# A change to a kernel

A Trainium2 kernel in raw Bass. Each change is traced through the code before it is run; then its result is given, and at the end why.

## The inputs

From the reference program:

~~~python
kernel_name = 'mk_seq_postln_d1_jaxref_r8_f908d2'
_drawn_inputs = setup_inputs
def setup_inputs(seed: int=0):
    np.random.seed(seed)
    _w = jnp.asarray
    def _L0_attn_setup():
        import jax, jax.numpy as jnp
        import numpy as np
        B, S, H, N, D = (2, 256, 128, 16, 64)
        PAD = -30000.0
        key = jax.random.key(seed)
        kx, kqkv, kout, krpe = jax.random.split(key, 4)
        x = jax.random.normal(kx, (B, S, H), jnp.float32)
        qkv = jax.random.normal(kqkv, (H, 3, N, D), jnp.float32) * H ** (-0.5)
        out_w = jax.random.normal(kout, (N, D, H), jnp.float32) * (N * D) ** (-0.5)
        rpe_bias = jax.random.normal(krpe, (N, S), jnp.float32) * 0.02
        return {'x': x, 'qkv': qkv, 'out_w': out_w, 'rpe_bias': rpe_bias}
    _L0_attn_in = _L0_attn_setup()
    def _L0_ffn_setup():
        import jax, jax.numpy as jnp
        import numpy as np
        DIM = 128
        def _reference_tuple_inner(x, W_r, W_k, W_v, mu_r, mu_k):
            B, T, C = x.shape
            x_prev = jnp.concatenate([jnp.zeros((B, 1, C), x.dtype), x[:, :-1, :]], axis=1)
            xr = mu_r * x + (1.0 - mu_r) * x_prev
            xk = mu_k * x + (1.0 - mu_k) * x_prev
            r = jax.nn.sigmoid(jnp.einsum('btc,dc->btd', xr, W_r))
            k = jnp.einsum('btc,dc->btd', xk, W_k)
            k_act = jnp.square(jax.nn.relu(k))
            out = r * jnp.einsum('btc,dc->btd', k_act, W_v)
            new_state = x[:, -1, :]
            return (out, new_state)
        key = jax.random.key(seed)
        ks = jax.random.split(key, 6)
        B, T, C = (8, 256, DIM)
        x = jax.random.normal(ks[0], (B, T, C), dtype=jnp.float32)
        s = 1.0 / np.sqrt(C)
        W_r = jax.random.uniform(ks[1], (C, C), jnp.float32, -s, s)
        W_k = jax.random.uniform(ks[2], (C, C), jnp.float32, -s, s)
        W_v = jax.random.uniform(ks[3], (C, C), jnp.float32, -s, s)
        mu_r = jax.random.uniform(ks[4], (C,), jnp.float32)
        mu_k = jax.random.uniform(ks[5], (C,), jnp.float32)
        return {'x': x, 'W_r': W_r, 'W_k': W_k, 'W_v': W_v, 'mu_r': mu_r, 'mu_k': mu_k}
    _L0_ffn_in = _L0_ffn_setup()
    _d = {'L0_attn_x': _L0_attn_in['x'], 'L0_attn_qkv': _L0_attn_in['qkv'], 'L0_attn_out_w': _L0_attn_in['out_w'], 'L0_attn_rpe_bias': _L0_attn_in['rpe_bias'], 'L0_ffn_W_r': _L0_ffn_in['W_r'], 'L0_ffn_W_k': _L0_ffn_in['W_k'], 'L0_ffn_W_v': _L0_ffn_in['W_v'], 'L0_ffn_mu_r': _L0_ffn_in['mu_r'], 'L0_ffn_mu_k': _L0_ffn_in['mu_k']}
    _x0 = _d['L0_attn_x']
    _d['L0_attn_x'] = jax.random.normal(jax.random.fold_in(jax.random.key(seed), 1), (4, 1024, 128), dtype=_x0.dtype)
    del _x0
    return _d
def setup_inputs(seed=0):
    import zlib
    import numpy as np
    out = dict(_drawn_inputs(seed))
    spreads = {}
    factors = {'L0_attn_rpe_bias': 6.542, 'L0_ffn_W_r': 3.161, 'L0_ffn_mu_r': 6.247}
    for name, (base, spread) in spreads.items():
        noise = np.random.default_rng([zlib.crc32(name.encode()), seed]).standard_normal(out[name].shape)
        drawn = base * np.exp(spread * noise) if base else spread * noise
        out[name] = jnp.asarray(drawn.astype(out[name].dtype))
    for name, factor in factors.items():
        out[name] = (out[name] * factor).astype(out[name].dtype)
    return out
~~~

## The kernel

This version passes the check below. Parts that the changes do not touch are left out, as marked.

~~~python
import concourse.bass as bass
from concourse import mybir
from contextlib import ExitStack
F32 = mybir.dt.float32
F32R = mybir.dt.float32r
ALU = mybir.AluOpType
ACT = mybir.ActivationFunctionType
BATCH, SEQ, C = 4, 1024, 128
HEADS, D, SPAN = 16, 64, 256
P = 128
PAIRS = HEADS // 2
PAIR_STEPS = BATCH * PAIRS
TILES = SEQ // P
GROUP = 4
NEAR = SPAN + P
FAR = SEQ - NEAR
MASKED = 30000.0
EPS = 1e-5
SCALE = -(D ** -0.5)
ROWS = [(h, i) for g in range(TILES // GROUP) for h in range(2) for i in range(GROUP * g, GROUP * g + GROUP)]
NROWS = len(ROWS)
LEAD = 5
PSLOTS = 8
def bank_list():
    out = []
    for r, (_, i) in enumerate(ROWS):
        for b0 in range(0, i + 1, 4):
            out.append((r, b0, min(4, i + 1 - b0)))
# ... lines 29 to 41 stand in the diff
CH = 13
def build(nc, x, qkv, out_w, rpe, w_r, w_k, w_v, mu_r, mu_k, out):
    seq_d = nc.dram_tensor("bias_by_distance", (HEADS, P, 4 * P), F32, kind="Internal").ap()
    toeplitz = bass.AP(seq_d.tensor, P - 1, [[P * 4 * P, HEADS], [4 * P - 1, P], [1, NEAR]])
    mix_d = nc.dram_tensor("mix_transposed", (PAIR_STEPS, P, SEQ), F32, kind="Internal").ap()
    xt_d = nc.dram_tensor("x_transposed", (BATCH, P, SEQ), F32, kind="Internal").ap()
    x_tiles = x.rearrange("b (t p) c -> p (b t) c", p=P)
# ... lines 49 to 52 left out
    with ExitStack() as ctx:
        def sb(name, shape, dt=F32):
            return ctx.enter_context(nc.sbuf_tensor(name, shape, dt))
        def ps(name, shape):
            return ctx.enter_context(nc.psum_tensor(name, shape, F32))
        def sem(name):
            return ctx.enter_context(nc.semaphore(name))
        ident = sb("ident", [P, P])
        wo = sb("wo", [P, PAIRS, C])
        w_t = sb("w_t", [P, 3, C])
        mu = sb("mu", [P, 4])
        eps = sb("eps", [P, 1])
        x_cur = sb("x_cur", [P, SEQ])
        w_cur = sb("w_cur", [P, 3, P])
        q_hi, q_lo, k_hi, k_lo = (sb(n, [P, SEQ], F32R) for n in ("q_hi", "q_lo", "k_hi", "k_lo"))
        v_new = sb("v_new", [P, 2, TILES, P])
        q_st = [sb(f"q_st{h}", [P, SEQ], F32R) for h in range(2)]
        kh_st = [sb(f"kh_st{h}", [P, SEQ], F32R) for h in range(2)]
        kl_st = [sb(f"kl_st{h}", [P, SEQ], F32R) for h in range(2)]
        v_cur = sb("v_cur", [P, TILES, P])
        table = sb("table", [P, 2, SEQ])
        prob = sb("prob", [P, PSLOTS, SEQ])
        low = sb("low", [P, NROWS])
        total = sb("total", [P, NROWS])
# ... lines 77 to 83 stand in the diff
        o_tile = sb("o_tile", [P, C])
        x1 = sb("x1", [P, C])
        x1_t = sb("x1_t", [P, 1 + SEQ])
        shift = sb("shift", [P, 2, P])
        xr_t = sb("xr_t", [P, P])
        xk_t = sb("xk_t", [P, P])
        gate1, k_act, y2 = xr_t, xk_t, y1
        y3, gate = shift[:, 0, :], shift[:, 1, :]
        stats = sb("stats", [P, 2, 6])
# ... lines 93 to 98 stand in the diff
        upper = pt[1][0][:, 0:2, :]
        w_raw = pt[1][1][:, 0, 0:3 * C].rearrange("p (a c) -> p a c", a=3)
        seq_sb = pt[0][0][0:HEADS, 2, :]
        ps_s = [ps(f"ps_s{k}", [P, SEQ]) for k in range(2)]
        ps_t = [ps(f"ps_t{k}", [P, 4 * P]) for k in range(2)]
        ps_o = ps("ps_o", [P, GROUP * P])
        ps_m = ps("ps_m", [P, 4 * P])
        s_in_x, s_in_w, s_in_rpe, s_in_mu = sem("in_x"), sem("in_w"), sem("in_rpe"), sem("in_mu")
        s_const = sem("const")
        s_zero = sem("zero")
        s_setup_t = sem("setup_transposed")
        s_xt = sem("xt_copied")
        s_wt = sem("wt_copied")
        s_rpe_t = sem("rpe_t")
        s_seq_mm = sem("seq_matmul")
        s_seq = sem("seq_ready")
        s_seq_dram = sem("seq_in_dram")
        s_xt_dram = sem("xt_in_dram")
        s_mu = sem("mu_ready")
        s_load = sem("pair_loaded")
        s_proj = sem("projected")
        s_hi = sem("hi_ready")
        s_lo = sem("lo_ready")
        s_v = sem("v_ready")
        s_stack = [sem(f"stacked{h}") for h in range(2)]
        s_table = [sem(f"table{h}") for h in range(2)]
        s_vcur = sem("v_cur_loaded")
        s_score = sem("scored")
        s_biased = sem("biased")
        s_exp = sem("exped")
        s_inv = sem("inverted")
        s_norm = sem("normalised")
        s_tr = sem("transposed")
        s_ev = [sem("evacuated_dve"), sem("evacuated_act")]
        s_pv = sem("mixed")
        s_o = sem("mix_evacuated")
        s_mix_d = [sem(f"mix_in_dram{g}") for g in range(2)]
        s_xres, s_mixt = sem("x_res_loaded"), sem("mix_tile_loaded")
        s_e1, s_e4, s_e6, s_e8 = sem("out_projected"), sem("x1_transposed"), sem("rk_projected"), sem("v_projected")
        s_chain = sem("tile_chain")
        s_ln = sem("log_var")
        s_rstd = sem("rstd_ready")
        s_x1t = sem("x1_t_ready")
# ... lines 142 to 150 stand in the diff
            before_tiles()
# ... lines 152 to 160 stand in the diff
            return [(n + 1, slot + LEAD - NROWS)] if more else []
        block = ctx.enter_context(nc.Block())
        @block.sync
        def _(sp):
            sp.dma_start(x_in[:, 0:TILES, :], x_tiles[:, 0:TILES, :]).then_inc(s_in_x, 16)
            sp.dma_start(rpe_in, rpe).then_inc(s_in_rpe, 16)
            sp.dma_start(w_cur[:, :, :], qkv_pairs[0, :, :, :]).then_inc(s_load, 16)
            sp.dma_start(x_in[:, TILES:, :], x_tiles[:, TILES:, :]).then_inc(s_in_x, 16)
            for n, w in enumerate((w_r, w_k, w_v)):
                sp.dma_start(w_raw[:, n, :], w).then_inc(s_in_w, 16)
            sp.dma_start(wo[:, :, :], wo_pairs).then_inc(s_in_w, 16)
            for n, m in enumerate((mu_r, mu_k)):
                sp.dma_start(mu[:, n:n + 1], m.rearrange("(c a) -> c a", a=1)).then_inc(s_in_mu, 16)
            sp.wait_ge(s_xt, 1)
            sp.dma_start(x_cur[:, :], x_t[:, 0:SEQ]).then_inc(s_load, 16)
# ... lines 176 to 183 left out
            def stack(h):
                own = slice(D * h, D * h + D)
                for dst, top, bottom in ((q_st[h], q_hi, q_lo), (kh_st[h], k_hi, k_hi), (kl_st[h], k_lo, k_lo)):
                    sp.dma_start(dst[0:D, :].bitcast(F32), top[own, :].bitcast(F32)).then_inc(s_stack[h], 16)
                    sp.dma_start(dst[D:P, :].bitcast(F32), bottom[own, :].bitcast(F32)).then_inc(s_stack[h], 16)
            sp.wait_ge(s_lo, 4)
            stack(0)
            stack(1)
# ... lines 192 to 198 stand in the diff
                sp.wait_ge(s_proj, NPROJ * m)
                lone(sp)
                sp.dma_start(w_cur[:, :, :], qkv_pairs[bass.ds(m % PAIRS, 1), :, :, :]).then_inc(s_load, 16)
                sp.dma_start(x_cur[:, :], xt_d[bass.ds(m // PAIRS % BATCH, 1), :, :]).then_inc(s_load, 16)
            def store_mix(n, g):
                sp.wait_ge(s_o, 2 * n + g + 2)
# ... lines 205 to 216 stand in the diff
                sp.dma_start(mix_tile[:, :, :], tiles[bass.ds(e // TILES, 1), bass.ds(e % TILES, 1), :, :, :])\
                    .then_inc(s_mixt, 16)
            def tile_store(n):
                sp.wait_ge(s_chain, CH * (n - TILE_LAG) + 2 * CH)
                lone(sp)
                sp.dma_start(out_rows[bass.ds((n - TILE_LAG) * P, P), :], o_tile[:, :]).then_inc(s_store, 16)
            def restack(n, h):
                rows = NROWS - GROUP * (1 - h)
                sp.wait_ge(s_score, NROWS * n + rows)
                stack(h)
                sp.wait_ge(s_biased, NROWS * n + rows + 2)
                lone(sp)
                sp.dma_start(table[:, h, FAR:],
# ... lines 230 to 236 stand in the diff
                    sp.dma_start(v_cur[:, :, :], v_new[:, bass.ds(n % 2, 1), :, :]).then_inc(s_vcur, 16)
                if more:
                    sp.wait_ge(s_lo, 4 * n + 8)
                    lone(sp)
                    restack(n, 0)
# ... lines 242 to 260 stand in the diff
            pool.wait_ge(s_const, 1)
            pool.affine_select(out=ident[:, :], in_=ident[:, :], compare_op=ALU.not_equal, fill=1.0, base=0,
                               pattern=[[-1, P]], channel_multiplier=1).then_inc(s_const, 1)
            pool.memset(upper, 1.0).then_inc(s_const, 1)
            pool.wait_ge(s_const, 3)
            pool.affine_select(out=upper, in_=upper, compare_op=ALU.is_gt, fill=0.0, base=-(NEAR - 1),
                               pattern=[[P, 2], [1, 4 * P]], channel_multiplier=1).then_inc(s_const, 1)
            pool.memset(table[:, :, 0:FAR], 0.0).then_inc(s_zero, 1)
            pool.memset(x1_t[:, 0:1], 0.0).then_inc(s_zero, 1)
            pool.memset(eps[:, :], EPS).then_inc(s_zero, 1)
            def normalise(n, r):
                width = P * (ROWS[r][1] + 1)
                pool.wait_ge(s_inv, NROWS * n + r + 1)
                row = prob[:, r % PSLOTS, 0:width]
                nc.gpsimd.tensor_tensor(row, row, inv[:, r:r + 1].broadcast_to([P, width]), ALU.mult)\
                    .then_inc(s_norm, 1)
# ... lines 277 to 282 stand in the diff
            for g in range(BATCH):
                act.wait_ge(s_setup_t, g + 1)
                nc.scalar.activation(x_t[:, SEQ * g:SEQ * g + SEQ], ps_s[g % 2][:, :], ACT.Copy).then_inc(s_xt, 1)
            def project(m, c):
                if c == 0 and not (isinstance(m, int) and m == 0):
                    for h in range(2):
                        act.wait_ge(s_stack[h], 96 * m)
                act.wait_ge(s_proj, NPROJ * m + c + 1)
                if c < 4:
                    dst, scale = (q_hi, SCALE) if c < 2 else (k_hi, 1.0)
                    half = slice(512 * (c % 2), 512 * (c % 2) + 512)
                    nc.scalar.activation(dst[:, half], ps_m[:, :], ACT.Copy, scale=scale).then_inc(s_hi, 1)
                else:
# ... lines 296 to 299 left out
                    nc.scalar.activation(v_new[:, bass.ds(m % 2, 1), half, :], ps_m[:, :].rearrange("p (a t d) -> p a t d", a=1, d=P),
                                         ACT.Copy).then_inc(s_v, 1)
            def exps(n, r):
                width = P * (ROWS[r][1] + 1)
                act.wait_ge(s_biased, NROWS * n + r + 3)
# ... lines 305 to 307 left out
            def evacuate(n, k):
# ... lines 309 to 312 left out
                act.wait_ge(s_tr, NBANKS * (n + 1) + k + 1)
                nc.scalar.activation(pt[h][g][:, b0:b0 + nb, P * (i % GROUP):P * (i % GROUP) + P],
                                     ps_t[1][:, 0:nb * P].rearrange("p (b s) -> p b s", s=P),
                                     ACT.Copy).then_inc(s_ev[1], 1)
            def tile_step(n, slot):
                e = n - TILE_LAG
                for which, at in ((0, LN1_RSTD), (1, LN2_RSTD)):
                    if slot == at:
                        act.wait_ge(s_chain, CH * (e + 1) + (3 if which == 0 else 12))
                        nc.scalar.activation(lnv[:, which:which + 1], mv[:, which, 1:2], ACT.Ln,
                                             bias=eps[:, 0:1]).then_inc(s_ln, 1)
                        act.wait_ge(s_ln, 2 * e + which + 1)
                        nc.scalar.activation(rstd[:, which:which + 1], lnv[:, which:which + 1], ACT.Exp,
                                             scale=-0.5).then_inc(s_rstd, 1)
                if slot == X1_T:
                    act.wait_ge(s_e4, e + 1)
                    lone(act)
                    nc.scalar.activation(x1_t[:, bass.ds(1 + (n - TILE_LAG) % TILES * P, P)], ps_m[:, 0:P], ACT.Copy)\
                        .then_inc(s_x1t, 1)
                if slot == RK_PROJ:
                    act.wait_ge(s_e6, e + 1)
                    nc.scalar.activation(gate, ps_m[:, 0:P], ACT.Exp, scale=-1.0)
                    nc.scalar.activation(k_act[:, :], ps_m[:, P:2 * P], ACT.Relu).then_inc(s_sig, 1)
            for c in range(NPROJ):
                project(0, c)
            act.wait_ge(s_zero, 3)
# ... lines 339 to 346 stand in the diff
                    for row in rows_ahead(n, more, slot):
                        exps(*row)
                    for k in range(1, NBANKS, 2):
                        if BANKS[k][0] == slot:
# ... lines 351 to 360 stand in the diff
            dve.sem_inc(s_ev[0], 1)
            dve.sem_inc(s_ev[1], 1)
            dve.sem_inc(s_o, 1)
            dve.sem_inc(s_chain, CH)
            dve.sem_inc(s_store, 16)
            dve.sem_inc(s_mix_d[0], 16)
            dve.sem_inc(s_mix_d[1], 16)
            dve.wait_ge(s_in_mu, 32)
            nc.vector.tensor_scalar(mu[:, 2:4], mu[:, 0:2], -1.0, 1.0, ALU.mult, ALU.add).then_inc(s_mu, 1)
            nc.vector.memset(seq_sb[:, NEAR:], MASKED).then_inc(s_seq, 1)
            dve.wait_ge(s_rpe_t, 1)
            nc.vector.tensor_copy(rpe_t, ps_t[0][:, 0:2 * HEADS].rearrange("p (a n) -> p a n", a=2)).then_inc(s_rpe_t, 1)
            dve.wait_ge(s_seq_mm, 1)
            nc.vector.tensor_copy(seq_sb[:, 0:NEAR], ps_t[1][0:HEADS, 0:NEAR]).then_inc(s_seq, 1)
            dve.wait_ge(s_wt, 1)
            nc.vector.tensor_copy(w_t[:, :, :], ps_o[:, 0:3 * P].rearrange("p (a n) -> p a n", a=3)).then_inc(s_wt, 1)
            def project(m, c):
                dve.wait_ge(s_hi, 4 * m + c + 1)
                hi, lo, scale = (q_hi, q_lo, SCALE) if c < 2 else (k_hi, k_lo, 1.0)
# ... lines 380 to 383 left out
            def bias(n, r):
# ... lines 385 to 389 left out
                dve.wait_ge(s_tr, NBANKS * (n if before > r else n + 1) + sum(b[0] <= before for b in BANKS))
                dve.wait_ge(s_score, NROWS * n + r + 1)
                lone(dve)
                nc.vector.tensor_tensor_reduce(prob[:, r % PSLOTS, 0:width], ps_s[r % 2][:, 0:width],
                                               table[:, h, SEQ - width:], 1.0, 3.0e38, ALU.add, ALU.min,
                                               low[:, r:r + 1]).then_inc(s_biased, 1)
            def invert(n, r):
                dve.wait_ge(s_exp, NROWS * n + r + 1)
# ... lines 398 to 406 left out
            def store_mix(n, g):
                dve.wait_ge(s_pv, 2 * n + g + 3)
                dve.wait_ge(s_mix_d[g], 16 * n + 16)
                nc.vector.tensor_copy(mix_sb[g][:, :], ps_o[:, :]).then_inc(s_o, 1)
            def tile_step(n, slot):
# ... lines 412 to 422 left out
                if slot == LN1:
                    dve.wait_ge(s_rstd, 2 * e + 1)
                    nc.vector.tensor_scalar(x1[:, :], y1[:, :], mv[:, 0, 0:1], rstd[:, 0:1],
                                            ALU.subtract, ALU.mult).then_inc(s_chain, 1)
                if slot == SHIFT:
                    dve.wait_ge(s_x1t, e + 1)
                    for a, dst in enumerate((xr_t, xk_t)):
                        ins = nc.vector.tensor_scalar(shift[:, a, :], x1_t[:, bass.ds((n - TILE_LAG) % TILES * P, P)],
# ... lines 431 to 433 left out
                    for a, dst in enumerate((xr_t, xk_t)):
                        ins = nc.vector.scalar_tensor_tensor(out=dst[:, :], in0=x1_t[:, bass.ds(1 + (n - TILE_LAG) % TILES * P, P)],
                                                             scalar=mu[:, a:a + 1], in1=shift[:, a, :],
                                                             op0=ALU.mult, op1=ALU.add)
                    ins.then_inc(s_chain, 1)
                if slot == RK_PROJ:
                    dve.wait_ge(s_sig, e + 1)
                    nc.vector.tensor_tensor(k_act[:, :], k_act[:, :], k_act[:, :], ALU.mult)
                    nc.vector.tensor_scalar(gate1[:, :], gate, 1.0, None, ALU.add).then_inc(s_chain, 1)
                if slot == GATE:
                    dve.wait_ge(s_chain, CH * (e + 1) + 7)
                    nc.vector.reciprocal(gate, gate1[:, :]).then_inc(s_chain, 1)
                if slot == V_PROJ:
                    dve.wait_ge(s_e8, e + 1)
                    dve.wait_ge(s_chain, CH * (e + 1) + 8)
                    link(nc.vector.tensor_tensor(y2[:, :], ps_m[:, 0:C], gate, ALU.mult), 9)
                    link(nc.vector.tensor_tensor(y3, y2[:, :], x1[:, :], ALU.add), 10)
                    link(nc.vector.bn_stats(stats[:, 1, :], y3), 11)
                    lone(dve)
                    nc.vector.bn_aggr(mv[:, 1, :], stats[:, 1, :]).then_inc(s_chain, 1)
                if slot == LN2:
                    dve.wait_ge(s_rstd, 2 * e + 2)
                    dve.wait_ge(s_store, 16 * e + 16)
                    nc.vector.tensor_scalar(o_tile[:, :], y3, mv[:, 1, 0:1], rstd[:, 1:2],
                                            ALU.subtract, ALU.mult).then_inc(s_chain, 1)
            for c in range(4):
                project(0, c)
            for r in range(LEAD):
                bias(0, r)
# ... lines 463 to 471 stand in the diff
                    for row in rows_ahead(n, more, slot):
                        bias(*row)
                    for row in rows_ahead(n, more, slot - 1):
                        invert(*row)
                    if prev and slot == MIX_FAR + TILES:
                        store_mix(n - 1, 1)
                    if slot == MIX_NEAR + GROUP:
                        store_mix(n, 0)
                    for k in range(0, NBANKS, 2):
                        if BANKS[k][0] == slot:
# ... lines 482 to 491 stand in the diff
            pe.wait_ge(s_in_rpe, 16)
            for a in range(2):
                ins = nc.tensor.transpose(ps_t[0][:, HEADS * a:HEADS * a + HEADS],
                                          pt[0][0][0:HEADS, 0, P * a:P * a + P], ident[0:HEADS, 0:HEADS])
            ins.then_inc(s_rpe_t, 1)
            for g in range(BATCH):
# ... lines 498 to 500 left out
                for t in range(TILES):
                    ins = nc.tensor.transpose(ps_s[g % 2][:, P * t:P * t + P], x_in[:, TILES * g + t, :], ident[:, :])
                ins.then_inc(s_setup_t, 1)
            pe.wait_ge(s_rpe_t, 2)
            pe.wait_ge(s_const, 4)
            for a in range(2):
                ins = nc.tensor.matmul(ps_t[1][0:HEADS, :], rpe_t[:, a, :], upper[:, a, :], start=(a == 0), stop=(a == 1))
            ins.then_inc(s_seq_mm, 1)
            pe.wait_ge(s_in_w, 64)
            for a in range(3):
                ins = nc.tensor.transpose(ps_o[:, P * a:P * a + P], w_raw[:, a, :], ident[:, :])
            ins.then_inc(s_wt, 1)
# ... lines 513 to 517 left out
            def wait_tile(e, matmuls):
                if matmuls in (0, 1):
                    pe.wait_ge(s_chain, CH * (e + matmuls) + (9 if matmuls == 0 else 1))
# ... lines 521 to 524 left out
                else:
                    pe.wait_ge(s_chain, CH * (e + 1) + 9)
            def project(m, c, tile_too):
# ... lines 528 to 533 left out
                if c < 4:
                    ins = nc.tensor.matmul(ps_m[:, :], w_cur[:, c // 2, :], x_cur[:, 512 * (c % 2):512 * (c % 2) + 512],
                                           start=True, stop=True)
                else:
                    for t in range(4):
                        at = P * (4 * (c - 4) + t)
                        ins = nc.tensor.matmul(ps_m[:, P * t:P * t + P], x_cur[:, at:at + P], w_cur[:, 2, :],
                                               start=True, stop=True)
                ins.then_inc(s_proj, 1)
            def score(n, r):
# ... lines 544 to 547 left out
                for c0 in range(0, P * (i + 1), 512):
                    cols = slice(c0, c0 + max(256, min(512, P * (i + 1) - c0)))
                    for k_st in (kh_st[h], kl_st[h]):
                        ins = nc.tensor.matmul(ps_s[r % 2][:, cols], q_st[h][:, P * i:P * i + P], k_st[:, cols],
                                               start=(k_st is kh_st[h]), stop=(k_st is kl_st[h]))
                ins.then_inc(s_score, 1)
            def transpose(n, r):
                pe.wait_ge(s_norm, NROWS * n + r + 1)
                for k in (k for k in range(NBANKS) if BANKS[k][0] == r):
                    _, b0, nb = BANKS[k]
                    pe.wait_ge(s_ev[k % 2], NBANKS // 2 * n + k // 2 + 1)
                    for b in range(nb):
                        at = P * (b0 + b)
                        ins = nc.tensor.transpose(ps_t[k % 2][:, P * b:P * b + P], prob[:, r % PSLOTS, at:at + P],
                                                  ident[:, :])
                    ins.then_inc(s_tr, 1)
            def mix(n, g, j):
                if j == 0:
                    if g == 0:
                        pe.wait_ge(s_vcur, 16 * n + 16)
                    for which in range(2):
                        pe.wait_ge(s_ev[which], NBANKS // 2 * n + (4 if g == 0 else 12) + 1)
                    pe.wait_ge(s_o, 2 * n + g + 1)
                    lone(pe)
                last = GROUP * (g + 1) - 1
                c0 = P * max(0, j - GROUP * g)
                for h in range(2):
                    ins = nc.tensor.matmul(ps_o[D * h:D * h + D, c0:], v_cur[:, j, D * h:D * h + D],
                                           pt[h][g][:, j, c0:], start=(j == 0), stop=(j == last))
                if j == last:
                    ins.then_inc(s_pv, 1)
            def tile_step(n, slot, more=False):
                e = n - TILE_LAG
                if more and slot in TILE_MATMULS:
                    wait_chunk(n + 1, sum(at <= slot for at in PROJ_SLOTS) - 1)
                if slot in TILE_MATMULS:
                    wait_tile(e, TILE_MATMULS.index(slot))
                if slot == OUT_PROJ:
                    pe.wait_ge(s_mixt, 16 * e + 16)
                    for p in range(PAIRS):
                        ins = nc.tensor.matmul(ps_m[:, 0:C], mix_tile[:, p, :], wo[:, p, :],
                                               start=(p == 0), stop=(p == PAIRS - 1))
                    ins.then_inc(s_e1, 1)
                if slot == X1_T:
                    pe.wait_ge(s_chain, CH * (e + 1) + 4)
                    nc.tensor.transpose(ps_m[:, 0:P], x1[:, :], ident[:, :]).then_inc(s_e4, 1)
                if slot == RK_PROJ:
                    pe.wait_ge(s_chain, CH * (e + 1) + 6)
                    nc.tensor.matmul(ps_m[:, 0:P], xr_t[:, :], w_t[:, 0, :], start=True, stop=True)
                    nc.tensor.matmul(ps_m[:, P:2 * P], w_t[:, 1, :], xk_t[:, :], start=True, stop=True)\
                        .then_inc(s_e6, 1)
                if slot == V_PROJ:
                    pe.wait_ge(s_chain, CH * (e + 1) + 7)
                    nc.tensor.matmul(ps_m[:, 0:C], k_act[:, :], w_t[:, 2, :], start=True, stop=True).then_inc(s_e8, 1)
            pe.sem_inc(s_tr, NBANKS)
            pe.sem_inc(s_pv, 2)
            pe.wait_ge(s_wt, 2)
            for c in range(NPROJ):
                project(0, c, False)
# ... lines 607 to 616 stand in the diff
                    for row in rows_ahead(n, more, slot):
                        score(*row)
                    if tile_too:
                        tile_step(n, slot, more)
                    if prev and 0 <= slot - MIX_FAR < TILES:
                        mix(n - 1, 1, slot - MIX_FAR)
# ... lines 623 to 632 stand in the diff
    import numpy as _np
    import concourse.bacc as _bacc
    from concourse import mybir as _mybir
    from concourse.bass_utils import run_bass_kernel_spmd as _run
    nc = _bacc.Bacc("TRN2", target_bir_lowering=False, num_devices=1)
    arrays, args = {}, []
    for name in _INS:
# ... lines 640 to 647 left out
~~~

## The check

Each version is built for the chip and then run in the instruction-level simulator with its race detector on. The run must end, and the outputs must be finite and agree with the reference within bounds. A version can fail by a data race, a semaphore race, a deadlock, NaN or inf, wrong values, a read of memory that it has not written, or a refusal by the build. The simulator fills memory that was never written with NaN and refuses most reads of bytes that still belong to an earlier tile.

## Change 1, to the kernel above

~~~diff
--- before.py
+++ after.py
@@ -29,13 +29,14 @@
     return out
 BANKS = bank_list()
 NBANKS = len(BANKS)
-PROJ_SLOTS = (1, 2, 3, 5, 6, 8)
+PROJ_SLOTS = (2, 3, 6, 7, 10, 14)
 NPROJ = len(PROJ_SLOTS)
 OUT_PROJ, LN1_RSTD, LN1 = 0, 1, 2
 X1_T, SHIFT = 4, 5
-RK_PROJ, GATE = 7, 8
-V_PROJ, LN2_RSTD, LN2 = 10, 11, 12
+RK_PROJ, GATE = 8, 9
+V_PROJ, LN2_RSTD, LN2 = 12, 13, 14
 TILE_MATMULS = (OUT_PROJ, X1_T, RK_PROJ, V_PROJ)
+WIDE = 4
 MIX_FAR = 0
 MIX_NEAR = 11
 TILE_LAG = PAIRS + 1
@@ -77,7 +78,6 @@
         inv = sb("inv", [P, NROWS])
         pt = [[sb(f"pt{h}{g}", [P, GROUP * (g + 1), GROUP * P]) for g in range(2)] for h in range(2)]
         mix_sb = [sb(f"mix_sb{g}", [P, GROUP * P]) for g in range(2)]
-        x_t = sb("x_t", [P, BATCH * SEQ])
         mix_tile = sb("mix_tile", [P, PAIRS, P])
         x_res = sb("x_res", [P, C])
         y1 = sb("y1", [P, C])
@@ -93,6 +93,15 @@
         mv = sb("mv", [P, 2, 2])
         lnv = sb("lnv", [P, 2])
         rstd = sb("rstd", [P, 2])
+        mix_last = sb("mix_last", [P, PAIRS - 1, SEQ])
+        x_last = x_cur[:, :].rearrange("p (t c) -> p t c", c=C)
+        y1_l, x1_l, shr_l, shk_l, xr_l, xk_l, gate_l, k_l = (prob[:, k, :] for k in range(8))
+        y3_l, o_l = shr_l, shk_l
+        stats_l = sb("stats_last", [P, 2, TILES, 6])
+        mv_l = sb("mv_last", [P, 2, TILES, 2])
+        lnv_l = sb("lnv_last", [P, 2, TILES])
+        rstd_l = sb("rstd_last", [P, 2, TILES])
+        x_t = mix_last[:, 0:BATCH, :].rearrange("p b s -> p (b s)")
         x_in = prob[:, 0:BATCH, :].rearrange("p a (t c) -> p (a t) c", c=C)
         rpe_in = pt[0][0][0:HEADS, 0, 0:SPAN]
         rpe_t = pt[0][0][:, 1, 0:2 * HEADS].rearrange("p (a n) -> p a n", a=2)
@@ -142,9 +151,13 @@
         s_sig = sem("exp_gate")
         s_store = sem("stored")
         s_own = sem("own_instruction")
+        last = {k: sem(f"last_{k}") for k in (
+            "x_loaded", "mix_loaded", "out_projected", "y1", "stats1", "mv1", "ln1", "rstd1", "x1",
+            "x1_transposed", "x1_t", "shifted", "xrk", "rk_projected", "exp_gate", "k_squared", "gate1", "gate",
+            "v_projected", "y2", "y3", "stats2", "mv2", "ln2", "rstd2", "out", "stored")}
         def lone(e):
             e.sem_inc(s_own, 1)
-        def drive(e, step, tile, before_tiles=lambda: None):
+        def drive(e, step, before_tiles=lambda: None):
             step(0, prev=False, tile_too=False, more=True)
             with e.Fori(1, TILE_LAG) as n:
                 step(n, prev=True, tile_too=False, more=True)
@@ -152,9 +165,6 @@
             with e.Fori(TILE_LAG, PAIR_STEPS - 1) as n:
                 step(n, prev=True, tile_too=True, more=True)
             step(PAIR_STEPS - 1, prev=True, tile_too=True, more=False)
-            step(PAIR_STEPS, prev=True, tile_too=False, more=None)
-            with e.Fori(PAIR_STEPS, PAIR_STEPS + TILE_LAG) as n:
-                tile(n)
         def rows_ahead(n, more, slot):
             if slot + LEAD < NROWS:
                 return [(n, slot + LEAD)]
@@ -192,7 +202,7 @@
             sp.wait_ge(s_v, 2)
             sp.dma_start(v_cur[:, :, :], v_new[:, 0, :, :]).then_inc(s_vcur, 16)
             sp.wait_ge(s_xt, BATCH)
-            sp.dma_start(xt_d.rearrange("b c s -> c b s"), x_t.rearrange("p (b s) -> p b s", b=BATCH)).then_inc(s_xt_dram, 16)
+            sp.dma_start(xt_d.rearrange("b c s -> c b s"), mix_last[:, 0:BATCH, :]).then_inc(s_xt_dram, 16)
             sp.wait_ge(s_seq_dram, 32)
             sp.wait_ge(s_xt_dram, 16)
             def loads(m):
@@ -205,12 +215,12 @@
                 lone(sp)
                 sp.dma_start(mix_d[bass.ds(n, 1), :, GROUP * P * g:GROUP * P * (g + 1)], mix_sb[g][:, :])\
                     .then_inc(s_mix_d[g], 16)
-            def tile_loads(n, tail=False):
+            def tile_loads(n):
                 sp.wait_ge(s_chain, CH * (n - TILE_LAG) + 1)
                 lone(sp)
                 sp.dma_start(x_res[:, :], x_rows[bass.ds((n - TILE_LAG) * P, P), :]).then_inc(s_xres, 16)
                 for g in range(2):
-                    sp.wait_ge(s_mix_d[g], 16 * PAIR_STEPS + 16 if tail else 16 * n)
+                    sp.wait_ge(s_mix_d[g], 16 * n)
                     lone(sp)
                 tiles = mix_d.rearrange("(b r) d (t s) -> b t d r s", r=PAIRS, s=P)
                 e = n - TILE_LAG
@@ -230,7 +240,7 @@
                              toeplitz[bass.ds((n + 1) % PAIRS * 2 + h, 1), :, :]).then_inc(s_table[h], 16)
             loads(1)
             def step(n, prev, tile_too, more):
-                if prev and more is not None:
+                if prev:
                     sp.wait_ge(s_v, 2 * n + 2)
                     sp.wait_ge(s_pv, 2 * n + 2)
                     lone(sp)
@@ -242,19 +252,32 @@
                 if prev:
                     store_mix(n - 1, 1)
                 if more:
+                    restack(n, 1)
+                if tile_too and more:
+                    tile_loads(n + 1)
+                if more:
                     loads(n + 2)
-                    restack(n, 1)
+                if not more:
+                    sp.wait_ge(s_proj, NPROJ * PAIR_STEPS)
+                    sp.dma_start(x_last, x_tiles[:, TILES * (BATCH - 1):, :]).then_inc(last["x_loaded"], 16)
+                    for g in range(2):
+                        sp.wait_ge(s_mix_d[g], 16 * PAIR_STEPS)
+                    sp.dma_start(mix_last[:, :, :], mix_d[PAIR_STEPS - PAIRS:PAIR_STEPS - 1, :, :]
+                                 .rearrange("r d s -> d r s")).then_inc(last["mix_loaded"], 16)
                 if tile_too:
-                    if more:
-                        tile_loads(n + 1)
                     tile_store(n)
-                if more is not None:
+                if more:
                     store_mix(n, 0)
-            def tile(n):
-                tile_loads(n, tail=True)
-                tile_store(n)
-            drive(sp, step, tile, before_tiles=lambda: tile_loads(TILE_LAG))
-            sp.wait_ge(s_store, 16 * BATCH * TILES + 16)
+            drive(sp, step, before_tiles=lambda: tile_loads(TILE_LAG))
+            tile_loads(PAIR_STEPS)
+            tile_store(PAIR_STEPS)
+            for w in range(TILES // WIDE):
+                sp.wait_ge(last["out"], w + 1)
+                sp.dma_start(out.rearrange("b (t p) c -> b p t c", p=P)[BATCH - 1, :, WIDE * w:WIDE * (w + 1), :],
+                             o_l[:, WIDE * P * w:WIDE * P * (w + 1)].rearrange("p (t c) -> p t c", c=C))\
+                    .then_inc(last["stored"], 16)
+            sp.wait_ge(last["stored"], 16 * TILES // WIDE)
+            sp.wait_ge(s_store, 16 * (BATCH - 1) * TILES + 16)
         @block.gpsimd
         def _(pool):
             pool.memset(ident[:, :], 0.0).then_inc(s_const, 1)
@@ -277,6 +300,11 @@
             with pool.Fori(0, PAIR_STEPS) as n:
                 for r in range(NROWS):
                     normalise(n, r)
+            for w in range(TILES // WIDE):
+                cols = slice(WIDE * P * w, WIDE * P * (w + 1))
+                pool.wait_ge(last["exp_gate"], w + 1)
+                nc.gpsimd.tensor_tensor(k_l[:, cols], k_l[:, cols], k_l[:, cols], ALU.mult)\
+                    .then_inc(last["k_squared"], 1)
         @block.scalar
         def _(act):
             nc.scalar.preload_act_table_set("natural_log_exp_and_others")
@@ -339,8 +367,6 @@
             for r in range(LEAD):
                 exps(0, r)
             def step(n, prev, tile_too, more):
-                if more is None:
-                    return
                 for slot in range(NROWS):
                     if more and slot in PROJ_SLOTS:
                         project(n + 1, PROJ_SLOTS.index(slot))
@@ -351,10 +377,31 @@
                             evacuate(n, k)
                     if tile_too:
                         tile_step(n, slot)
-            def tile(n):
-                for slot in range(NROWS):
-                    tile_step(n, slot)
-            drive(act, step, tile)
+            drive(act, step)
+            for slot in range(NROWS):
+                tile_step(PAIR_STEPS, slot)
+            def ln_rstd(which, w):
+                tiles = slice(WIDE * w, WIDE * (w + 1))
+                act.wait_ge(last[f"mv{which + 1}"], w + 1)
+                nc.scalar.activation(lnv_l[:, which, tiles], mv_l[:, which, tiles, 1], ACT.Ln, bias=eps[:, 0:1])\
+                    .then_inc(last[f"ln{which + 1}"], 1)
+                act.wait_ge(last[f"ln{which + 1}"], w + 1)
+                nc.scalar.activation(rstd_l[:, which, tiles], lnv_l[:, which, tiles], ACT.Exp, scale=-0.5)\
+                    .then_inc(last[f"rstd{which + 1}"], 1)
+            groups = [(w, slice(WIDE * P * w, WIDE * P * (w + 1))) for w in range(TILES // WIDE)]
+            for w, cols in groups:
+                ln_rstd(0, w)
+            act.wait_ge(s_chain, CH * ((BATCH - 1) * TILES) + 6)
+            for w, cols in groups:
+                act.wait_ge(last["x1_transposed"], w + 1)
+                nc.scalar.activation(x1_t[:, 1 + cols.start:1 + cols.stop], ps_s[1][:, cols], ACT.Copy)\
+                    .then_inc(last["x1_t"], 1)
+            for w, cols in groups:
+                act.wait_ge(last["rk_projected"], w + 1)
+                nc.scalar.activation(gate_l[:, cols], ps_s[0][:, cols], ACT.Exp, scale=-1.0)
+                nc.scalar.activation(k_l[:, cols], ps_t[w][:, :], ACT.Relu).then_inc(last["exp_gate"], 1)
+            for w, cols in groups:
+                ln_rstd(1, w)
         @block.vector
         def _(dve):
             dve.sem_inc(s_biased, 2)
@@ -463,9 +510,6 @@
                 if r:
                     invert(0, r - 1)
             def step(n, prev, tile_too, more):
-                if more is None:
-                    store_mix(n - 1, 1)
-                    return
                 for slot in range(NROWS):
                     if more and slot in PROJ_SLOTS[:4]:
                         project(n + 1, PROJ_SLOTS.index(slot))
@@ -482,10 +526,69 @@
                             evacuate(n, k)
                     if tile_too:
                         tile_step(n, slot)
-            def tile(n):
-                for slot in range(NROWS):
-                    tile_step(n, slot)
-            drive(dve, step, tile)
+            drive(dve, step)
+            for slot in range(NROWS):
+                if slot == SHIFT:
+                    store_mix(PAIR_STEPS - 1, 1)
+                tile_step(PAIR_STEPS, slot)
+            def each(w):
+                return range(WIDE * w, WIDE * (w + 1))
+            def norm_stats(which, w, y):
+                for t in each(w):
+                    ins = nc.vector.bn_stats(stats_l[:, which, t, :], y[:, P * t:P * t + P])
+                ins.then_inc(last[f"stats{which + 1}"], 1)
+                dve.wait_ge(last[f"stats{which + 1}"], w + 1)
+                lone(dve)
+                for t in each(w):
+                    ins = nc.vector.bn_aggr(mv_l[:, which, t, :], stats_l[:, which, t, :])
+                ins.then_inc(last[f"mv{which + 1}"], 1)
+            def normed(which, w, y, dst, done):
+                dve.wait_ge(last[f"rstd{which + 1}"], w + 1)
+                for t in each(w):
+                    ins = nc.vector.tensor_scalar(dst[:, P * t:P * t + P], y[:, P * t:P * t + P],
+                                                  mv_l[:, which, t, 0:1], rstd_l[:, which, t:t + 1],
+                                                  ALU.subtract, ALU.mult)
+                ins.then_inc(done, 1)
+            groups = [(w, slice(WIDE * P * w, WIDE * P * (w + 1))) for w in range(TILES // WIDE)]
+            dve.wait_ge(s_tr, NBANKS * (PAIR_STEPS + 1))
+            dve.wait_ge(last["x_loaded"], 16)
+            for w, cols in groups:
+                dve.wait_ge(last["out_projected"], w + 1)
+                nc.vector.tensor_tensor(y1_l[:, cols], ps_s[0][:, cols], x_cur[:, cols], ALU.add)\
+                    .then_inc(last["y1"], 1)
+                dve.wait_ge(last["y1"], w + 1)
+                norm_stats(0, w, y1_l)
+            for w, cols in groups:
+                normed(0, w, y1_l, x1_l, last["x1"])
+            for w, cols in groups:
+                dve.wait_ge(last["x1_t"], w + 1)
+                for a, dst in enumerate((shr_l, shk_l)):
+                    ins = nc.vector.tensor_scalar(dst[:, cols], x1_t[:, cols], mu[:, 2 + a:3 + a], None, ALU.mult)
+                ins.then_inc(last["shifted"], 1)
+                dve.wait_ge(last["shifted"], w + 1)
+                for a, (dst, shifted) in enumerate(((xr_l, shr_l), (xk_l, shk_l))):
+                    ins = nc.vector.scalar_tensor_tensor(out=dst[:, cols], in0=x1_t[:, 1 + cols.start:1 + cols.stop],
+                                                         scalar=mu[:, a:a + 1], in1=shifted[:, cols],
+                                                         op0=ALU.mult, op1=ALU.add)
+                ins.then_inc(last["xrk"], 1)
+            for w, cols in groups:
+                dve.wait_ge(last["exp_gate"], w + 1)
+                nc.vector.tensor_scalar(gate_l[:, cols], gate_l[:, cols], 1.0, None, ALU.add)\
+                    .then_inc(last["gate1"], 1)
+                dve.wait_ge(last["gate1"], w + 1)
+                nc.vector.reciprocal(gate_l[:, cols], gate_l[:, cols]).then_inc(last["gate"], 1)
+            for w, cols in groups:
+                dve.wait_ge(last["v_projected"], w + 1)
+                dve.wait_ge(last["gate"], w + 1)
+                nc.vector.tensor_tensor(y1_l[:, cols], ps_s[1][:, cols], gate_l[:, cols], ALU.mult)\
+                    .then_inc(last["y2"], 1)
+                dve.wait_ge(last["y2"], w + 1)
+                nc.vector.tensor_tensor(y3_l[:, cols], y1_l[:, cols], x1_l[:, cols], ALU.add)\
+                    .then_inc(last["y3"], 1)
+                dve.wait_ge(last["y3"], w + 1)
+                norm_stats(1, w, y3_l)
+            for w, cols in groups:
+                normed(1, w, y3_l, o_l, last["out"])
         @block.tensor
         def _(pe):
             pe.wait_ge(s_const, 2)
@@ -607,10 +710,6 @@
             for r in range(LEAD):
                 score(0, r)
             def step(n, prev, tile_too, more):
-                if more is None:
-                    for j in range(TILES):
-                        mix(n - 1, 1, j)
-                    return
                 for slot in range(NROWS):
                     if more and slot in PROJ_SLOTS:
                         project(n + 1, PROJ_SLOTS.index(slot), tile_too)
@@ -623,10 +722,49 @@
                     if 0 <= slot - MIX_NEAR < GROUP:
                         mix(n, 0, slot - MIX_NEAR)
                     transpose(n, slot)
-            def tile(n):
-                for slot in range(NROWS):
-                    tile_step(n, slot)
-            drive(pe, step, tile)
+            drive(pe, step)
+            def out_project(w):
+                for t in range(WIDE * w, WIDE * (w + 1)):
+                    for p in range(PAIRS - 1):
+                        nc.tensor.matmul(ps_s[0][:, P * t:P * t + P], mix_last[:, p, P * t:P * t + P], wo[:, p, :],
+                                         start=(p == 0), stop=False)
+            groups = [(w, slice(WIDE * P * w, WIDE * P * (w + 1))) for w in range(TILES // WIDE)]
+            tile_step(PAIR_STEPS, OUT_PROJ)
+            for j in range(TILES):
+                mix(PAIR_STEPS - 1, 1, j)
+            tile_step(PAIR_STEPS, X1_T)
+            pe.wait_ge(last["mix_loaded"], 16)
+            pe.wait_ge(s_biased, NROWS * PAIR_STEPS + 2)
+            out_project(0)
+            tile_step(PAIR_STEPS, RK_PROJ)
+            out_project(1)
+            tile_step(PAIR_STEPS, V_PROJ)
+            for w, cols in groups:
+                pe.wait_ge(s_o, 2 * (PAIR_STEPS - 1) + w + 2)
+                for t in range(WIDE):
+                    ins = nc.tensor.matmul(ps_s[0][:, cols.start + P * t:cols.start + P * t + P],
+                                           mix_sb[w][:, P * t:P * t + P], wo[:, PAIRS - 1, :], start=False, stop=True)
+                ins.then_inc(last["out_projected"], 1)
+            for w, cols in groups:
+                pe.wait_ge(last["x1"], w + 1)
+                for t in range(WIDE * w, WIDE * (w + 1)):
+                    ins = nc.tensor.transpose(ps_s[1][:, P * t:P * t + P], x1_l[:, P * t:P * t + P], ident[:, :])
+                ins.then_inc(last["x1_transposed"], 1)
+            for which in range(2):
+                pe.wait_ge(s_ev[which], NBANKS // 2 * PAIR_STEPS + 1)
+            for w, cols in groups:
+                pe.wait_ge(last["xrk"], w + 1)
+                for t in range(WIDE * w, WIDE * (w + 1)):
+                    nc.tensor.matmul(ps_s[0][:, P * t:P * t + P], xr_l[:, P * t:P * t + P], w_t[:, 0, :],
+                                     start=True, stop=True)
+                nc.tensor.matmul(ps_t[w][:, :], w_t[:, 1, :], xk_l[:, cols], start=True, stop=True)\
+                    .then_inc(last["rk_projected"], 1)
+            for w, cols in groups:
+                pe.wait_ge(last["k_squared"], w + 1)
+                for t in range(WIDE * w, WIDE * (w + 1)):
+                    ins = nc.tensor.matmul(ps_s[1][:, P * t:P * t + P], k_l[:, P * t:P * t + P], w_t[:, 2, :],
+                                           start=True, stop=True)
+                ins.then_inc(last["v_projected"], 1)
 _INS = ['L0_attn_x', 'L0_attn_qkv', 'L0_attn_out_w', 'L0_attn_rpe_bias', 'L0_ffn_W_r', 'L0_ffn_W_k', 'L0_ffn_W_v',
         'L0_ffn_mu_r', 'L0_ffn_mu_k']
 def kernel(**inputs):
~~~

### Trace

1. Hunks in order.
   - Projection slots become (2,3,6,7,10,14), tile slots move, and `WIDE = 4` is new.
   - `x_t` loses its own buffer and becomes a view of the new `mix_last` [P,7,1024].
   - `*_l` names are views of `prob` slots 0..7, and `x_last` is a view of `x_cur`. Small stats buffers and 27 semaphores are added.
   - `drive` loses `tile` and the steps at `PAIR_STEPS` and later.
   - SP: `tile_loads(n+1)` moves before `loads(n+2)`. The last step loads `x_last` and `mix_last`, and the final stores go out in two groups.
   - Pool squares `k_l`. ACT, DVE and PE get batched code for the last batch. PE accumulates the output projection in `ps_s[0]`, takes transposes and V in `ps_s[1]`, and takes K in `ps_t[w]`.

2. Space, in bytes per partition.
   - ident 512, wo 4096, w_t 1536, mu and eps 20, x_cur 4096, w_cur 1536: 11796.
   - hi/lo 16384, v_new 8192, stacks 24576, v_cur 4096, table 8192, prob 32768, low/total/inv 192: 106196.
   - pt 49152, mix_sb 4096, mix_tile 4096, x_res/y1/o_tile/x1 2048, x1_t 4100, shift 1024, xr/xk 1024, small stats 80: 171816.
   - mix_last 28672 and the last-batch stats 640: 201128.
   - The Trainium skill's SBUF page gives about 208 KiB usable, 212992. It fits. PSUM stays at 4+2+1+1 = 8 banks.

3. Does `x_t` inside `mix_last` collide? SP stores it to `xt_d` and executes `sp.wait_ge(s_xt_dram, 16)` before any loop. The first `x_cur` load reads it too, and projection 0 precedes `s_proj` 192, for which SP waits. The overlay is ordered.

4. Tile numbering. `tile_step(PAIR_STEPS)` has e = 32-9 = 23, the last tile of batch 2. Batch 3 is the batched part. The final store wait is 16*24+16 = 400, which is the initial 16 plus 24 stores. The count is met.

5. Does the tail deadlock on the mix?
   - `s_mix_d[g]`: 16 initially plus stores of pairs 0..30 gives 512, and both `16 * PAIR_STEPS` and DVE's `16*31+16` equal 512.
   - PE `mix(31,1,0)` waits `s_o >= 64`: 1 + 62 + the near half of pair 31 = 64.
   - DVE `store_mix(31,1)` waits `s_pv >= 66`: 2 + 64.
   - PE then waits `s_o` at 64 and 65, which those two copies supply.
   - DVE does the copy at SHIFT, after LN1. PE issues the mix between OUT_PROJ and X1_T. Neither waits in a circle.

6. SP order in a middle step, n=12. `restack(12,1)` needs scores of pair 12. `tile_loads(13)` needs `s_chain` 13*4+1 = 53, the first chain increment of e=3, and that tile is stepped in step 12 at slot 0. `loads(14)` needs `s_proj` 84, reached at slot 14 of step 12. Nothing there depends on a later SP command. The `wait_chunk` body and part of PE's `wait_tile` are left out, so their arithmetic stays unjudged.

7. `x_cur` at the end. Step 30 has `more` true, so it runs `loads(32)`, which waits `s_proj >= 192` and writes `x_cur` from batch 0. Step 31 waits `s_proj >= 192` again, already met, and issues `x_last` into the same bytes. Does anything wait on the `s_load` increments of m=32? No printed line does: PE projects only up to m=31. The skill's DMA page states that two DMAs on one queue are not ordered. The two writes are therefore ordered by no printed semaphore. A whole attention step lies between them in time, so the values very likely come out as intended. Whether the detector counts same-queue DMAs as ordered is not shown.

8. Is `prob` free for `y1_l` and the others? DVE waits `s_tr >= NBANKS*33`: the initial NBANKS plus 32 pairs, all transposes read. Pool's writes precede those transposes. DVE's first write is ordered.

9. `ps_s[0]`: PE waits `s_biased >= 514`, the initial 2 plus 512 rows, so all scores were read. The `ps_t` reuse waits `s_ev` at 8*n-style totals plus 1, covering every evacuation. The banks are free.

10. How does the output projection accumulate? `out_project(0)` runs t=0..3, each with p=0..6, `start=(p == 0), stop=False`, into columns 128t..128t+127 of `ps_s[0]`. Columns 0..511 are 2048 bytes, one bank, and all four tiles write all 128 partitions.
    - t=0, p=0 clears the bank and sets bits of columns 0..127. p=1..6 add.
    - t=1, p=0 starts again in the same bank. By the PSUM page a first matmul clears the written bits over the whole 2 KiB bank on the written quadrants. Columns 0..127 keep data but lose their bits.
    - t=2 clears the bits of t=1, and t=3 those of t=2. Only columns 384..511 end with bits set.
    `out_project(1)` does the same for t=4..7 in the second bank.

11. Are the groups closed before the next one starts? No. The eighth pair comes afterwards: `mix_sb[w][:, P * t:P * t + P], wo[:, PAIRS - 1, :], start=False, stop=True`. For t=0,1,2 the bits are clear, so the product overwrites the sum of seven pairs. For t=3 it adds. Likewise tiles 4,5,6 are wrong and 7 is right. The intervening RK and V matmuls write `ps_m`, another bank, and restore no bits.

12. Do other places share this pattern? `score` finishes each 512-column bank before the next. `mix` starts its two heads on partitions 0..63 and 64..127, separate quadrants. The new R and V matmuls are single `start=True` groups, complete at once, and clearing bits does not alter their data. Only the split projection starts another group in a bank and quadrants where one is still open.

13. Size of the error. `y1_l` for six of batch 3's eight tiles becomes x plus one pair's contribution instead of eight. Attention over up to 1024 keys with unit-scale scores gives an output of roughly 0.1 beside x of about 1. After normalisation an error of about a tenth stays, finite, in 768 of 4096 rows. The hi/lo split of q and k suggests bounds far tighter than that.

14. The remaining tail. `y1` → stats → aggr each wait their semaphore. `k_squared` follows `exp_gate`, and Pool touches only SBUF. V writes `ps_s[1]` after `k_squared`, which follows ACT's `x1_t` reads. `x1_t` column 0 stays zero, as batch 3 needs. Narrow operands are all fp32. Nothing else breaks.

15. Weighing. The bit clearing of steps 10 and 11 holds on every schedule and, by the PSUM page, gives wrong sums on a chip. The `x_cur` double write of step 7 is unordered but far apart in time, so a data race report is the second possibility. Wrong values are forecast.

Verdict before the run: it gives wrong values (chance of passing: 7 in 100).

### Result

The version failed with a data race.

~~~text
RaceCondition: Single-core race (core 0)
WRITE(x_cur) without proper synchronization with prior op WRITE(x_cur) that updates pair_loaded to 1056, but this WRITE only waited on pair_loaded >= 1024. Both are SDMA packets (numbered per (queue, engine) ring, over the whole run, in the order their producers registered them): prior is packets on HWDGE queue of SP (qSPDynamicHW) engines 0,1,2,3,4,5,6,7,8,9,10,11,12,13,14,15 (#682 on engine 0); current is packets on HWDGE queue of SP (qSPDynamicHW) engines 0,1,2,3,4,5,6,7,8,9,10,11,12,13,14,15 (#687 on engine 0): same ring (engine 0), but no packet from #682 up to (not including) #687 carrie [cut]
Prior Instruction I-399 :  SP DMACopy out=[dt.float32@x_cur_set:[[1024, 128], [1, 1024]], R64[SP_bcreg0_lo:SP_bcreg0_hi]] in=[dt.float32@x_transposed_set:R[SP_tmp_397][[1024, 128], [1, 1024]], R64[SP_bcreg0_lo:SP_bcreg0_hi]] queue=qSPDynamicHW mode=Copy oob_is_err=True cce_op=AluOpType.bypass single_packet=False ant_dge_precooked=True  update:S[pair_loaded]+=16
Current Instruction I-432 :  SP DMACopy wait:S[projected]>=192 out=[dt.float32@x_cur_set:[[1024, 128], [128, 8], [1, 128]]] in=[dt.float32@in_L0_attn_x_set+393216:[[128, 128], [16384, 8], [1, 128]]] queue=qSPDynamicHW mode=Copy oob_is_err=True cce_op=AluOpType.bypass single_packet=False ant_dge_precooked=True  update:S[last_x_loaded]+=16
~~~

## Trying a fix

Step 7 found it: `loads(32)` raises `pair_loaded` to 1056, but `x_last` rewrites `x_cur` with only 1024 ordered before it. SP must wait for 32 * 32 + 32 = 1056. Steps 10 and 11 also hold: each bank needs one `start`, from its first matmul.

~~~diff
--- before.py
+++ after.py
@@ -260,4 +260,5 @@
                 if not more:
                     sp.wait_ge(s_proj, NPROJ * PAIR_STEPS)
+                    sp.wait_ge(s_load, 32 * PAIR_STEPS + 32)
                     sp.dma_start(x_last, x_tiles[:, TILES * (BATCH - 1):, :]).then_inc(last["x_loaded"], 16)
                     for g in range(2):
@@ -728,5 +729,5 @@
                     for p in range(PAIRS - 1):
                         nc.tensor.matmul(ps_s[0][:, P * t:P * t + P], mix_last[:, p, P * t:P * t + P], wo[:, p, :],
-                                         start=(p == 0), stop=False)
+                                         start=(p == 0 and t % WIDE == 0), stop=False)
             groups = [(w, slice(WIDE * P * w, WIDE * P * (w + 1))) for w in range(TILES // WIDE)]
             tile_step(PAIR_STEPS, OUT_PROJ)
~~~

The count 1056 is the total of 33 loads of 32, so the wait closes the write pair and adds no circle, because `loads(32)` is already issued. In each bank the first product clears all written bits, later tiles overwrite once and then add, and the eighth pair adds too. The risks are another unordered access in the long tail, which the first report hid, and an objection to groups left open together. Passing is the likelier outcome. Chance of passing: 77 in 100.

The patched version stopped with an error in the simulator.

~~~text
RuntimeError: I-3711: start=False matmul into ps_s0 outside an open accumulation group in that PSUM bank (none started, already stopped, or the data belongs to another group): missing start=True?
~~~

### A second try, on top of the first

The first try's race is no longer reported, but its `start` patch fell short: the simulator refuses I-3711, a `start=False` matmul into `ps_s0` outside an open group. In the eighth pair's loop every tile has `stop=True`, so after its first tile the bank's group is already stopped, and the next tile's `start=False` product lay outside it. A `start` per tile would restore the overwriting of steps 10 and 11. The repair here opens one group over all 512 columns of each bank before its tiles add. `table[:, :, 0:FAR]` is zero and later loads write only from FAR, so a zero product can open it without changing the sums. The group must stay open until the last tile of the eighth pair, hence one `stop` there. `mix` is the precedent: a full-width opener, narrower adds and a narrow last `stop`.

~~~diff
--- before.py
+++ after.py
@@ -726,8 +726,10 @@
             drive(pe, step)
             def out_project(w):
+                nc.tensor.matmul(ps_s[0][:, WIDE * P * w:WIDE * P * (w + 1)], table[:, 0, 0:P], table[:, 0, 0:WIDE * P],
+                                 start=True, stop=False)
                 for t in range(WIDE * w, WIDE * (w + 1)):
                     for p in range(PAIRS - 1):
                         nc.tensor.matmul(ps_s[0][:, P * t:P * t + P], mix_last[:, p, P * t:P * t + P], wo[:, p, :],
-                                         start=(p == 0 and t % WIDE == 0), stop=False)
+                                         start=False, stop=False)
             groups = [(w, slice(WIDE * P * w, WIDE * P * (w + 1))) for w in range(TILES // WIDE)]
             tile_step(PAIR_STEPS, OUT_PROJ)
@@ -745,5 +747,6 @@
                 for t in range(WIDE):
                     ins = nc.tensor.matmul(ps_s[0][:, cols.start + P * t:cols.start + P * t + P],
-                                           mix_sb[w][:, P * t:P * t + P], wo[:, PAIRS - 1, :], start=False, stop=True)
+                                           mix_sb[w][:, P * t:P * t + P], wo[:, PAIRS - 1, :],
+                                           start=False, stop=(t == WIDE - 1))
                 ins.then_inc(last["out_projected"], 1)
             for w, cols in groups:
~~~

Each bank now has one opener of 512 columns, 32 adds and one stop. The zeros come from Pool before ACT passes `s_zero` at 3, and the chain through exps and normalise orders PE after them. The opener adds only zero. The remaining risks are the simulator's view of two banks of `ps_s[0]` held open together and a later access in the tail that no run has reached. A pass is the likelier outcome. Chance of passing: 80 in 100.

The patched version passed the check.

The run confirms the patched version as a whole under the detector and the group check; it was not run on a chip. The wait cures the race. The adds that no longer carry a `start` for each tile cure the lost sums. By the written-bit rule the first try's flags would do that too, so the single `stop` serves the simulator's group check. That an add after the eighth pair's first `stop` was what this check refused is inferred: its message names several causes. The first try's run already tested the wait: PE waits for `mix_loaded`, whose DMA SP issues after `x_last`, before the refused matmul, and no race was reported. No run tested the cure of the sums without the wait. The patch costs two extra matmuls and makes SP wait out an unused prefetch, but keeps the early projection. The printed lines show no other place to mend.

## Why change 1 failed

For the race, the deciding rule is on the Trainium skill's DMA page: one engine or queue does not order a DMA after an earlier DMA's write to the same bytes, and a wait for the completion semaphore does. Within one ring, a later write is not ordered after an earlier write.

The earlier passing kernel also issued `loads(32)`, but nothing printed there wrote or read `x_cur` afterwards. Each earlier reload waited for projections that had used the previous load.

The second fault falls under the Trainium skill's PSUM page: a first matmul clears the written bits of the whole bank on its quadrants, so a later add into a column left without its bit overwrites. The simulator also wants each of these adds inside an open group. One opener as wide as the bank, and one `stop` at the end, meet both.

A chip has the same hazard in `x_cur`: batch 0 data could land over batch 3. Other waits of step 31 lie between, so a visible error is improbable there (not run).

The trace in hindsight. Step 7 found the pair and the rule, then discounted it because "a whole attention step lies between them in time". Elapsed time is no ordering. Nor is the gap a whole step: `loads(32)` can issue once the last projection is done at slot 14 of step 30, and `x_last` follows `store_mix(30, 1)`, whose DVE copy stands at slot 8 of step 31. It left open whether the detector counts one queue as ordered, although the page it cited says the queue gives no order. Counting `s_load` would have shown how much was owed. Step 15 then ranked a value fault first, though an unordered write is caught during the run, before outputs are compared.

Step 9's "8*n-style totals" is wrong: `NBANKS` is 24, so the wait is 12*32+1 = 385. Its conclusion stands.

Step 13's 768 rows are two short. The token shift reads the previous row of `x1_t`, so the first rows of tiles 3 and 7 would take a wrong neighbour from tiles 2 and 6, which makes 770.

The second fault, steps 10 and 11, follows from the PSUM page, and the first run stopped before any outputs were compared. No run showed the wrong values themselves. The first try's single `start` of 128 columns fits the page's bit rule, but the simulator refused a later `start=False` add of that try.

To carry over. When a new DMA writes a buffer after a prefetching loop, check that a wait covers the loop's last prefetch, which no engine may consume; a consumer's count for the previous load, the same queue or elapsed time does not order it.
